# A change to a kernel

A Trainium2 kernel in raw Bass. Each change is traced through the code before it is run; then its result is given, and at the end why.

## The inputs

The reference program's inputs, by name, type and shape:

~~~text
x: float32 [3125, 256]
src: int32 [50000]
dst: int32 [50000]
L0_gnn_thetas: float32 [3, 256, 256]
L0_gnn_phis: float32 [3, 256, 256]
L0_gnn_gammas: float32 [3, 256]
L0_gnn_betas: float32 [3, 256]
L0_mix_wq: float32 [256, 256]
L0_mix_bq: float32 [256]
L0_mix_wk: float32 [256, 256]
L0_mix_bk: float32 [256]
L0_mix_wv: float32 [256, 256]
L0_mix_bv: float32 [256]
L0_mix_wo: float32 [256, 256]
L0_mix_bo: float32 [256]
L0_ffn_gamma: float32 [256]
L0_ffn_beta: float32 [256]
L0_ffn_Wr: float32 [256, 8]
L0_ffn_br: float32 [8]
L0_ffn_W1: float32 [8, 256, 512]
L0_ffn_b1: float32 [8, 512]
L0_ffn_W2: float32 [8, 512, 256]
L0_ffn_b2: float32 [8, 256]
~~~

## The kernel

This version passes the check below. Parts that the changes do not touch are left out, as marked.

~~~python
from contextlib import ExitStack
import numpy as np
import concourse.bass as bass
from concourse import mybir
F32 = mybir.dt.float32
F16 = mybir.dt.float16
I32 = mybir.dt.int32
U32 = mybir.dt.uint32
ALU = mybir.AluOpType
ACT = mybir.ActivationFunctionType
AX_X = mybir.AxisListType.X
RMAX = bass.bass_isa.ReduceOp.max
P = 128
N = 3125
D = 256
H2 = D // P
NT = -(-N // P)
# ... lines 18 to 26 left out
LAYERS = 3
MID = NP // 2
ROWS = NP + 1
K = 8
WIN = 56 * K
NW = -(-(NE + NE // P + 2 * NT) // WIN)
NEG = -3.0e38
# ... lines 34 to 39 left out
U = 5
def build(nc, t, out):
    ctx = ExitStack()
    with ctx:
# ... lines 44 to 46 left out
        def sem(name):
            phase_sems.append(nc.alloc_semaphore(name=name))
            return phase_sems[-1]
# ... lines 50 to 69 left out
        table_dram = dram("table_dram", (NW, P, WIN), I32)
        tile_dram = dram("tile_dram", (NW, WIN), I32)
# ... lines 72 to 74 left out
        a_rows = [dram(f"a_rows{l}", (ROWS, D)) for l in range(LAYERS)]
        def flat(ap):
            return ap.rearrange("p a b -> p (a b)")
        held = ctx.enter_context(nc.semaphore("held"))
        def hold(eng, semaphore, value):
            eng.wait_ge(semaphore, value)
            eng.sem_inc(held, 1)
# ... lines 82 to 84 left out
        rowid = sb("rowid", [P, NT], I32)
        nodeid = sb("nodeid", [P, NT], I32)
        xin = sb("xin", [P, NT, D + 1])
        nwin = sb("nwin", [1, 1], I32)
        nstep = sb("nstep", [1, P], I32)
# ... lines 90 to 99 left out
        rank_i = sb2("rank_i", [P, NT], I32)
        q_h = sb2("q_h", [P, NT], F16)
        with ExitStack() as c1:
# ... lines 103 to 105 left out
            src_r = sb1("src_r", [100, q4, EB], I32)
            dst_r = sb1("dst_r", [100, q4, EB], I32)
            lo_i = sb1("lo_i", [100, q4, EB], I32)
            hi_i = sb1("hi_i", [100, q4, EB], I32)
# ... lines 110 to 136 left out
            iota_i = sb1("iota_i", [P, NT], I32)
# ... lines 138 to 141 left out
            tq_i = sb1("tq_i", [P, 2, NT], I32)
            tq_f = sb1("tq_f", [P, 2, NT])
            idv = sb1("idv", [P, NT], I32)
# ... lines 145 to 152 left out
            small_i = sb1("small_i", [1, 2], I32)
# ... lines 154 to 164 left out
            with nc.Block() as block:
                @block.gpsimd
                def _(pool):
# ... lines 168 to 172 left out
                    pool.iota(wf[:], [[WIN // K, P]], base=0, channel_multiplier=0,
# ... lines 174 to 245 left out
                def _(act):
                    act.sem_inc(hist_used, 2)
# ... lines 248 to 256 left out
                def _(dve):
                    count = [0]
                    def step(ins, made=None):
                        ins.then_inc(dve1, 1)
                        count[0] += 1
                        dve.wait_ge(dve1, count[0])
                        if made is not None:
                            dve.sem_inc(made, 1)
# ... lines 265 to 292 left out
                    dve.tensor_copy(xin[:, :, D:D + 1].bitcast(I32), idv[:].unsqueeze(2))
                    dve.wait_ge(hist_used, NC + 2)
                    step(dve.tensor_copy(chunk_sum[:, :, 1:NS + 1], within[:, :, SB, :].rearrange("p s t -> p t s")))
                    step(dve.tensor_tensor_scan(flat(chunk_pre[:]), flat(not_first_c[:]), flat(chunk_sum[:]), 0.0,
# ... lines 297 to 306 left out
                    dve.sem_inc(bins_made, 1)
# ... lines 308 to 312 left out
                    dve.sem_inc(earlier_made, 1)
                    for g in range(1, U):
                        step(dve.tensor_tensor(bins_before[:, g], bins_before[:, g - 1], bins_upto[:, U - 1, g - 1, :],
                                               ALU.add))
                        dve.sem_inc(earlier_made, 1)
# ... lines 318 to 335 left out
                    dve.sem_inc(tmax_ready, 1)
# ... lines 337 to 345 left out
                    spw = WIN // K
                    step(dve.tensor_scalar(small[:, 0:1], slotbase[0:1, NT:NT + 1], float(K - 1), None, ALU.add))
                    step(dve.tensor_copy(small_i[:, 0:1], small[:, 0:1]))
                    step(dve.tensor_scalar(small_i[:, 1:2], small_i[:, 0:1], K.bit_length() - 1, None,
# ... lines 350 to 358 left out
        with ExitStack() as c3:
# ... lines 360 to 377 left out
            tab_i = sb3("tab_i", [P, WIN], I32)
            gnum_i = sb3("gnum_i", [WIN // 4, 4], I32)
# ... lines 380 to 382 left out
            tof = sb3("tof", [WIN // 4, 4], I32)
# ... lines 384 to 402 left out
            with nc.Block() as block:
                @block.gpsimd
                def _(pool):
# ... lines 406 to 412 left out
                    pool.iota(pad_row[:, :, D:D + 1].bitcast(I32).rearrange("p a o -> p (a o)"), [[P, 2]], base=N,
                              channel_multiplier=1).then_inc(made2, 1)
                    for h in range(NT):
                        pool.indirect_dma_start(
                            x_perm, bass.IndirectOffsetOnAxis(ap=rank_i[:, h:h + 1].bitcast(U32), axis=0),
# ... lines 418 to 421 left out
                def _(sp):
                    windows = sp.value_load(nwin[0:1, 0:1], min_val=1, max_val=NW)
                    with sp.Fori(0, windows) as w:
                        with sp.Fori(0, NC // 2) as j:
                            for i in range(2):
                                hold(sp, lot_ready, w * NC + 2 * j + i + 1)
                                sp.dma_start(lo_bc[i][:], lo_dram[bass.ds((2 * j + i) * (CB * EB), CB * EB)]
                                             .partition_broadcast(P)).then_inc(lo_loaded[i], 16)
                        hold(sp, table_made, w + 1)
# ... lines 431 to 434 left out
                        hold(sp, table_stored, w * 32 + 32)
# ... lines 436 to 470 left out
                        def step(c, i, fronts, loads):
                            cc = w * NC + c
                            def tables(qd):
                                if qd % 3 == 0:
                                    pe.wait_ge(ohq_ready, cc * 2 + qd // 3 + 1)
                                for b in range(4 * qd, 4 * qd + 4):
                                    pe.wait_ge(ohg_ready, cc * CB + b + 1)
                                    pe.matmul(ps[7][:, 0:WIN], ohq[i][:, b, :], ohg[b % RG][:], start=False, stop=False,
                                              skip_group_check=True).then_inc(hot_used, 1)
                            if fronts:
                                front(cc + 2, c + 2, i, tables)
                            else:
                                for qd in range(QD):
                                    tables(qd)
# ... lines 485 to 506 left out
                        def step(c, i, fronts, loads):
                            cc = w * NC + c
                            act.wait_ge(gq_ready, cc + 1)
                            for hb in range(2):
                                b0, b1 = (0, 12) if hb == 0 else (12, CB)
                                for b in range(b0, b1):
                                    ins = act.activation(far[hb][:, b - b0, :], iota[0:EB, 0:P], ACT.Abs,
                                                         bias=gq[i][:, b, 1:2], scale=-1.0)
                                ins.then_inc(far_ready, 1)
                                act.wait_ge(far_ready, cc * 2 + hb + 1)
                                act.wait_ge(hot_used, cc * CB + hot0 - 2 * CB + b1)
                                act.activation(ohq[i][:, b0:b1, :], far[hb][:, 0:b1 - b0, :], ACT.Relu, bias=1.0,
                                               scale=-1.0).then_inc(ohq_ready, 1)
                        chunk_steps(act, step)
                @block.vector
                def _(dve):
# ... lines 523 to 528 left out
                    dve.sem_inc(lot_ready, 2)
                    dve.sem_inc(r_read, 2)
                    dve.sem_inc(hot_used, hot0)
# ... lines 532 to 537 left out
                    dve.sem_inc(win_read, 1)
# ... lines 539 to 569 left out
                            dve.wait_ge(r_read, cc + 3)
                            for hb in range(2):
                                ins = dve.tensor_reduce(gq[i][:, hb * (CB // 2):(hb + 1) * (CB // 2), :], rm[hb][:],
                                                        AX_X, ALU.add)
                            ins.then_inc(gq_ready, 1)
                        def step(c, i, fronts, loads):
                            cc = w * NC + c
                            dve.wait_ge(gq_ready, cc + 1)
                            for qd in range(QD):
                                if fronts:
                                    mask(cc + 2, qd)
                                for b in range(4 * qd, 4 * qd + 4):
                                    dve.wait_ge(hot_used, cc * CB + b + 1 - RG + hot0)
                                    dve.tensor_scalar(ohg[b % RG][:], iota[0:EB, :], gq[i][:, b, 0:1],
                                                      dv_e[:, bass.ds(c * CB + b, 1)], ALU.is_equal, ALU.mult
                                                      ).then_inc(ohg_ready, 1)
                            if loads:
                                one_hots(c + 3, 1 - i)
                            if fronts:
                                dve.wait_ge(ohq_ready, cc * 2 + 2)
                                pick(cc + 2, c + 2, i)
                        for c in range(3):
                            one_hots(c, c % 2)
                            if c < 2:
                                for qd in range(QD):
                                    mask(w * NC + c, qd)
                                pick(w * NC + c, c, c)
                        chunk_steps(dve, step)
                        dve.wait_ge(win_done, w + 1)
                        dve.tensor_scalar(tab_i[:], ps[7][:, 0:WIN], float(MID), None, ALU.add).then_inc(win_read, 1)
                        dve.tensor_tensor(tcmp[:], slotbase[0:WIN // 4, 1:NT].unsqueeze(1).broadcast_to([WIN // 4, 4, NT - 1]),
                                          gnum[:].unsqueeze(2).broadcast_to([WIN // 4, 4, NT - 1]),
                                          ALU.is_le).then_inc(table_chain, 1)
                        dve.wait_ge(table_chain, w * 2 + 1)
                        dve.tensor_reduce(tsum[:], tcmp[:], AX_X, ALU.add).then_inc(table_chain, 1)
                        dve.wait_ge(table_chain, w * 2 + 2)
                        dve.tensor_scalar(wshift[:], wshift[:], float(WIN), None, ALU.add)
                        dve.tensor_scalar(gnum[:], gnum[:], float(WIN), None, ALU.add)
                        dve.tensor_scalar(tof[:], tsum[:], float(D), None, ALU.mult).then_inc(table_made, 1)
                        dve.wait_ge(table_made, w + 1)
        c2.close()
        end_phase()
        c4 = ExitStack()
        ctx.callback(c4.close)
        def sb4(name, shape, dt=F32):
            return c4.enter_context(nc.sbuf_tensor(name, shape, dt))
        cR = ExitStack()
        ctx.callback(cR.close)
        def sbr(name, shape, dt=F32):
            return cR.enter_context(nc.sbuf_tensor(name, shape, dt, side="right"))
        w_ab = sbr("w_ab", [P, LAYERS, H2, 2 * D])
        b_rows = sbr("b_rows", [P, NT, D])
# ... lines 622 to 628 stand in the diff
        tab = sbr("tab", [P, WIN], I32)
        tiles_of = sbr("tiles_of", [1, WIN], I32)
        best = sbr("best", [P, NT * D])
        first_step = sbr("first_step", [1, P], I32)
        issued = sbr("issued", [1, P], I32)
        def tile_loop(eng, body, last=None):
            for k in range(U):
                body(0, k, False)
            with eng.Fori(1, NT // U - (last is not None)) as i:
                for k in range(U):
                    body(i, k, True)
            if last is not None:
                for k in range(U):
                    last(NT // U - 1, k)
        def flat(ap):
            return ap.rearrange("p a b -> p (a b)")
        def group_loop(eng, body):
            body(0, False)
            with eng.Fori(1, NT // U) as i:
                body(i, True)
# ... lines 649 to 685 stand in the diff
            def __init__(self, l, take_tile):
                self.l, self.take_tile = l, take_tile
                self.xs_ready, self.b_ready, self.b_read = (sem(f"{s}_{l}") for s in ("xs_ready", "b_ready", "b_read"))
            def tensor(self, pe):
                def body(i, k, again):
                    pe.wait_ge(self.xs_ready, i * U + k + 1)
                    if again:
                        pe.wait_ge(self.b_read, (i - 1) * U + k + 1)
                    for h in range(H2):
                        mm = pe.matmul(ps[k][:, 0:D], xs[k][:, h, :], w_ab[:, self.l, h, D:2 * D], start=h == 0,
                                       stop=h == 1)
                    mm.then_inc(self.b_ready, 1)
                tile_loop(pe, body)
                pe.wait_ge(self.b_read, NT)
            def scalar(self, act):
                def body(i, again):
                    for k in range(U):
                        if again:
                            act.wait_ge(self.b_ready, (i - 1) * U + k + 1)
                        self.take_tile(i * U + k, k).then_inc(self.xs_ready, 1)
                    for k in range(U):
                        act.wait_ge(self.b_ready, i * U + k + 1)
                        act.copy(flat(b_rows[:, bass.ds(i * U + k, 1), :]), ps[k][:, 0:D]).then_inc(self.b_read, 1)
                group_loop(act, body)
        c5 = ExitStack()
        cR.callback(c5.close)
        def sb5(name, shape, dt=F32):
            return c5.enter_context(nc.sbuf_tensor(name, shape, dt, side="right"))
        QC = 400
        NQ = NP // QC
        w_kv = sb5("w_kv", [P, H2, 2 * D])
        w_q = sb5("w_q", [P, H2, D])
        w_o = sb5("w_o", [P, H2, D])
        b_kv = sb5("b_kv", [1, 2 * D])
        b_q = sb5("b_q", [P, H2])
        nb_q = sb5("nb_q", [P, H2])
        b_o = sb5("b_o", [P, H2])
        same = sb5("same", [P, P])
        kv_bd = sb5("kv_bd", [P, H2, P])
        ks_bd = sb5("ks_bd", [P, H2, P])
        ks_col = sb5("ks_col", [P, H2])
        ones_row = sb5("ones_row", [1, P])
        q_pos = sb5("q_pos", [P, H2, QC])
        q_exp = sb5("q_exp", [P, H2, QC])
        den = sb5("den", [P, H2, QC])
        quot = sb5("quot", [P, H2, QC])
        k_pos = [sb5(f"k_pos{k}", [P, D]) for k in range(U)]
        k_exp = [sb5(f"k_exp{k}", [P, D]) for k in range(U)]
        vf = [sb5(f"vf{k}", [P, H2, P + 1]) for k in range(U)]
        loaded3, x_loaded, neg_made, neg_stored = sem("loaded3"), sem("x_loaded"), sem("neg_made"), sem("neg_stored")
        w_sub, w_turned, w_copied = sem("w_sub"), sem("w_turned"), sem("w_copied")
        dve3, norm_ready, x_turned, x_copied = sem("dve3"), sem("norm_ready"), sem("x_turned"), sem("x_copied")
        var_ready, std_ready = sem("var_ready"), sem("std_ready")
        LOADS3 = 16 * (10 + 2 * LAYERS)
        with ExitStack() as c6:
# ... lines 741 to 748 left out
            stats = sb6("stats", [P, NT, 6])
            mv = sb6("mv", [P, NT, 2])
            rstd = sb6("rstd", [P, NT])
            with nc.Block() as block:
                @block.sync
                def _(sp):
# ... lines 755 to 775 left out
                    for l in range(LAYERS):
                        sp.dma_start(a_rows[l][MID:MID + 1, :], neg_row[:]).then_inc(neg_stored, 16)
# ... lines 778 to 780 left out
                def _(pe):
# ... lines 782 to 792 left out
                    def body(i, k, again):
                        pe.wait_ge(norm_ready, i * U + k + 1)
                        if again:
                            pe.wait_ge(x_copied, (i - 1) * U + k + 1)
                        for h in range(H2):
                            mm = pe.transpose(ps[k][:, h * P:(h + 1) * P], xr[k][:, h * P:(h + 1) * P], ident[:])
                        mm.then_inc(x_turned, 1)
                    tile_loop(pe, body)
                @block.scalar
                def _(act):
# ... lines 803 to 809 left out
                    def body(i, k, again):
                        act.wait_ge(x_turned, i * U + k + 1)
                        act.copy(f_t[:, :, bass.ds((i * U + k) * P, P)],
                                 ps[k][:, 0:D].rearrange("p (h q) -> p h q", h=H2)).then_inc(x_copied, 1)
                    tile_loop(act, body)
                @block.vector
                def _(dve):
                    dve.memset(neg_row[:], NEG).then_inc(neg_made, 1)
# ... lines 818 to 821 left out
                    ids = xin[:, :, D:D + 1].bitcast(I32).rearrange("p t o -> p (t o)")
                    dve.tensor_copy(rowid[:], ids)
# ... lines 824 to 826 left out
                    for n in range(NT):
                        dve.bn_stats(stats[:, n, :], xin[:, n, 0:D])
# ... lines 829 to 832 left out
                    for n in range(NT):
                        ins = dve.bn_aggr(mv[:, n, :], stats[:, n, :])
# ... lines 835 to 846 left out
                    def body(i, k, again):
                        n = i * U + k
                        if again:
                            dve.wait_ge(x_turned, (i - 1) * U + k + 1)
                        dve.tensor_scalar(xr[k][:], flat(xin[:, bass.ds(n, 1), 0:D]),
                                          flat(mv[:, bass.ds(n, 1), 0:1]), rstd[:, bass.ds(n, 1)],
                                          ALU.subtract, ALU.mult).then_inc(norm_ready, 1)
                    tile_loop(dve, body)
        rows0 = ProjectRows(0)
        with nc.Block() as block:
            @block.scalar
            def _(act):
                def body(i, k, again):
                    if again:
                        act.wait_ge(rows0.a_ready, (i - 1) * U + k + 1)
                    act.copy(xs[k][:], f_t[:, :, bass.ds((i * U + k) * P, P)]).then_inc(rows0.in_ready, 1)
                tile_loop(act, body)
# ... lines 864 to 867 left out
        HK = K // 2
        class Attention:
            def __init__(self):
                (self.in_ready, self.kv_ready, self.kv_read, self.k_neg, self.k_done, self.kv_used, self.kv_sum,
# ... lines 872 to 876 left out
            def tensor(self, pe):
                def kv_body(i, again, last=False):
                    for k in range(U):
                        pe.wait_ge(self.in_ready, i * U + k + 1)
# ... lines 881 to 930 left out
            def scalar(self, act):
                def kv_body(i, again):
                    for k in range(U):
                        if again:
                            act.wait_ge(self.kv_ready, (i - 1) * U + k + 1)
                        act.copy(xs[k][:], f_t[:, :, bass.ds((i * U + k) * P, P)]).then_inc(self.in_ready, 1)
# ... lines 937 to 987 left out
        assert FIXED * K < -(-NE // P) and FIXED < WIN // K
        ALONE = 16
        assert ALONE + 4 * NQ < -(-NE // (P * K)) and ALONE + 4 * NQ < WIN // K
        for l in range(LAYERS):
            first_set, tab_loaded, idx_set, used, win_over = (
                sem(f"{s}_{l}") for s in ("first_set", "tab_loaded", "idx_set", "used", "win_over"))
            landed = [gsem(f"landed{k}_{l}") for k in range(K)]
# ... lines 995 to 999 left out
            with nc.Block() as block:
# ... lines 1001 to 1008 left out
                    if l == 0:
                        attention.scalar(act)
                @block.sync
                def _(sp):
                    windows = sp.value_load(nwin[0:1, 0:1], min_val=1, max_val=NW)
                    with sp.Fori(0, windows) as w:
                        hold(sp, win_over, w + 1)
                        sp.dma_start(tab[:], table_dram[bass.ds(w, 1)].rearrange("o p g -> (o p) g")
                                     ).then_inc(tab_loaded, 16)
                        sp.dma_start(tiles_of[:], tile_dram[bass.ds(w, 1)]).then_inc(tab_loaded, 16)
                @block.gpsimd
                def _(pool):
                    windows = pool.value_load(nwin[0:1, 0:1], min_val=1, max_val=NW)
                    pool.wait_ge(first_set, 1)
                    pool.wait_ge(tab_loaded, 32)
                    for s in range(FIXED * K):
                        pool.wait_ge(used, s + 1)
                        pool.indirect_dma_start(
                            ring[s % K][:], None, a_rows[l],
                            bass.IndirectOffsetOnAxis(ap=tab[:, s:s + 1].bitcast(U32), axis=0)
                        ).then_inc(landed[s % K], 16)
                    pool.sem_inc(idx_set, 2 * FIXED)
                    with pool.Fori(0, windows) as w:
                        hold(pool, tab_loaded, w * 32 + 32)
                        steps = pool.value_load(nstep[0:1, bass.ds(w, 1)], min_val=1, max_val=WIN // K)
                        done = pool.value_load(issued[0:1, bass.ds(w, 1)], min_val=0, max_val=FIXED)
                        with pool.Fori(done, steps) as c:
                            gc = w * (WIN // K) + c
                            for h in range(2):
                                hold(pool, used, gc * K + (h + 1) * HK)
                                pool.tensor_copy(slot_idx[h][:], tab[:, bass.ds(c * K + h * HK, HK)]
                                                 ).then_inc(idx_set, 1)
                                hold(pool, idx_set, gc * 2 + h + 1)
                                for k in range(HK):
                                    pool.indirect_dma_start(
                                        ring[h * HK + k][:], None, a_rows[l],
                                        bass.IndirectOffsetOnAxis(ap=slot_idx[h][:, k:k + 1].bitcast(U32), axis=0)
                                    ).then_inc(landed[h * HK + k], 16)
                @block.vector
                def _(dve):
                    windows = dve.value_load(nwin[0:1, 0:1], min_val=1, max_val=NW)
                    def gather_step(w, c):
                        gc = w * (WIN // K) + c
                        _, offs = nc.values_load_multi_w_load_instructions(
                            tiles_of[0:1, bass.ds(c * K, K)], engines=[mybir.EngineType.DVE],
                            min_val=0, max_val=(NT - 1) * D)
                        for k in range(K):
                            m = best[:, bass.ds(offs[k], D)]
                            dve.wait_ge(landed[k], gc * 16 + 16)
                            dve.wait_ge(used, gc * K + K + k)
                            dve.tensor_tensor(m, m, ring[k][:], ALU.max).then_inc(used, 1)
                    dve.memset(first_step[:, 0:1], ALONE + 4 * NQ if l == 0 else 0)
# ... lines 1061 to 1069 stand in the diff
                            gather_step(0, c)
                        def chunk(i, again):
                            for s in range(4):
                                gather_step(0, ALONE + i * 4 + s)
                                if s % 2 == 0:
                                    attention.divide(dve, i, s // 2, again)
                        chunk(0, False)
                        with dve.Fori(1, NQ) as i:
                            chunk(i, True)
                    with dve.Fori(0, windows) as w:
                        dve.wait_ge(tab_loaded, w * 32 + 32)
                        steps = dve.value_load(nstep[0:1, bass.ds(w, 1)], min_val=1, max_val=WIN // K)
                        done = dve.value_load(first_step[0:1, bass.ds(w, 1)], min_val=0, max_val=ALONE + 4 * NQ)
                        with dve.Fori(done, steps) as c:
                            gather_step(w, c)
                        dve.sem_inc(win_over, 1)
            if l == 0:
                c5.close()
                agg_t = sb4("agg_t", [P, H2, NP])
                st = [sbr(f"st{k}", [P, D]) for k in range(U)]
            sum_ready, sum_turned, agg_copied, dve5 = (
                sem(f"{s}_{l}") for s in ("sum_ready", "sum_turned", "agg_copied", "dve5"))
            bn_ready, bvar_ready, bstd_ready = (sem(f"{s}_{l}") for s in ("bn_ready", "bvar_ready", "bstd_ready"))
            bstats = sb4(f"bstats_{l}", [P, H2, 7, 6])
            bmv = sb4(f"bmv_{l}", [P, H2, 2])
            scale = sb4(f"scale_{l}", [P, H2])
            shift = sb4(f"shift_{l}", [P, H2])
            rows = ProjectRows(l + 1) if l + 1 < LAYERS else None
            def apply_norm(n, k, scale=scale, shift=shift):
                for h in range(H2):
                    ins = nc.scalar.activation(xs[k][:, h, :], agg_t[:, h, bass.ds(n * P, P)], ACT.Relu,
                                               bias=shift[:, h:h + 1], scale=scale[:, h:h + 1])
                return ins
            if rows is None:
                before, ones = sb4("before", [P, P]), sb4("ones", [P, P])
                iota_e, iota_j = sb4("iota_e", [P, EXPERTS]), sb4("iota_j", [P, 64])
                regions = sb4("regions", [1, U * EXPERTS])
                w_r, b_r = sb4("w_r", [P, H2, EXPERTS]), sb4("b_r", [P, EXPERTS])
                made5, small_loaded = sem("made5"), sem("small_loaded")
            with nc.Block() as block:
                @block.tensor
                def _(pe):
                    def body(i, k, again):
                        pe.wait_ge(sum_ready, i * U + k + 1)
                        if again:
                            pe.wait_ge(agg_copied, (i - 1) * U + k + 1)
                        for h in range(H2):
                            mm = pe.transpose(ps[k][:, h * P:(h + 1) * P], st[k][:, h * P:(h + 1) * P], ident[:])
                        mm.then_inc(sum_turned, 1)
                    tile_loop(pe, body)
                    pe.wait_ge(agg_copied, NT)
                    if rows:
                        rows.tensor(pe)
                @block.scalar
                def _(act):
                    def body(i, k, again):
                        act.wait_ge(sum_turned, i * U + k + 1)
                        act.activation(agg_t[:, :, bass.ds((i * U + k) * P, P)],
                                       ps[k][:, 0:D].rearrange("p (h q) -> p h q", h=H2), ACT.Relu
                                       ).then_inc(agg_copied, 1)
                    tile_loop(act, body)
                    act.wait_ge(bvar_ready, 1)
                    act.activation(scale[:], scale[:], ACT.Sqrt).then_inc(bstd_ready, 1)
                    act.wait_ge(bn_ready, 1)
                    def body(i, k, again):
                        if again:
                            act.wait_ge(rows.a_ready, (i - 1) * U + k + 1)
                        apply_norm(i * U + k, k).then_inc(rows.in_ready, 1)
                    if rows:
# ... lines 1139 to 1161 stand in the diff
                    dve.tensor_scalar(scale[:], bmv[:, :, 1], EPS, None, ALU.add).then_inc(bvar_ready, 1)
                    dve.wait_ge(bstd_ready, 1)
                    step(dve.reciprocal(scale[:], scale[:]))
                    step(dve.tensor_tensor(scale[:], scale[:], bn_w[:, 0, l, :], ALU.mult))
                    step(dve.tensor_tensor(shift[:], bmv[:, :, 0], scale[:], ALU.mult))
                    dve.tensor_tensor(shift[:], bn_w[:, 1, l, :], shift[:], ALU.subtract).then_inc(bn_ready, 1)
                    if rows:
                        rows.vector(dve)
                if rows:
                    block.gpsimd(rows.gpsimd)
                else:
                    @block.gpsimd
                    def _(pool):
                        pool.memset(before[:], 1.0).then_inc(made5, 1)
                        pool.memset(ones[:], 1.0).then_inc(made5, 1)
                        pool.wait_ge(made5, 2)
                        pool.affine_select(out=before[:], in_=before[:], compare_op=ALU.is_gt, fill=0.0, base=0,
                                           pattern=[[1, P]], channel_multiplier=-1).then_inc(made5, 1)
                        pool.iota(iota_e[:], [[1, EXPERTS]], base=0, channel_multiplier=0,
                                  allow_small_or_imprecise_dtypes=True).then_inc(made5, 1)
                        pool.iota(iota_j[:], [[1, 64]], base=0, channel_multiplier=0,
                                  allow_small_or_imprecise_dtypes=True).then_inc(made5, 1)
                        pool.iota(regions[:], [[0, U], [NP, EXPERTS]], base=0, channel_multiplier=0,
                                  allow_small_or_imprecise_dtypes=True).then_inc(made5, 1)
                        pool.wait_ge(made5, 6)
                    @block.sync
                    def _(sp):
                        sp.dma_start(w_r[:], t["L0_ffn_Wr"].rearrange("(h p) e -> p h e", p=P)).then_inc(small_loaded, 16)
                        sp.dma_start(b_r[:], t["L0_ffn_br"].partition_broadcast(P)).then_inc(small_loaded, 16)
                        for col, name in ((gam, "L0_ffn_gamma"), (bet, "L0_ffn_beta")):
                            sp.dma_start(col[:], t[name].rearrange("(h p) -> p h", p=P), allow_slow_non_contiguous=True
                                         ).then_inc(small_loaded, 16)
                        sp.wait_ge(small_loaded, 64)
            if rows is not None:
                end_phase()
        added = [gsem(f"added{k}") for k in range(2)]
        SUMS = [(NT + 1) // 2, NT // 2]
        def send_sum(pool, n):
            r = P if n < NT - 1 else LAST
            pool.indirect_dma_start(
                acc, bass.IndirectOffsetOnAxis(ap=nodeid[0:r, n:n + 1].bitcast(U32), axis=0),
                xin[0:r, n, 0:D], None).then_inc(added[n % 2], 16)
        cR.close()
        ET = (2 * N) // P + EXPERTS
        JOBS = 64
        REGION = NT
        INITS = 3
        HC = HID // P
        GU = NT // U
        YB, ZB = 3, 2
        c9 = ExitStack()
        ctx.callback(c9.close)
# ... lines 1214 to 1219 left out
        expert_of = sb9("expert_of", [1, JOBS], I32)
        tile_at = sb9("tile_at", [1, JOBS], I32)
        before_i = sb9("before_i", [1, 3, JOBS], I32)
        expert_f = sb9("expert_f", [P, JOBS])
        npairs = sb9("npairs", [1, 1], I32)
        w_loaded, sent = sem("w_loaded"), gsem("sent")
        with ExitStack() as c10:
# ... lines 1227 to 1235 left out
            idx8 = sb10("idx8", [P, U, 8], U32)
# ... lines 1237 to 1246 left out
            place = sb10("place", [P, GU, 2, U], I32)
            place_f = sb10("place_f", [P, 2, U])
            cnt_i = sb10("cnt_i", [P, 2, EXPERTS], I32)
# ... lines 1250 to 1256 left out
            jp_i = sb10("jp_i", [1, 2], I32)
# ... lines 1258 to 1267 left out
            with nc.Block() as block:
                @block.sync
                def _(sp):
# ... lines 1271 to 1273 left out
                    sp.dma_start(flat(b1[:]), t["L0_ffn_b1"].rearrange("e o -> (e o)").partition_broadcast(P)
                                 ).then_inc(w_loaded, 16)
                    sp.dma_start(flat(b2[:]), t["L0_ffn_b2"].rearrange("e o -> (e o)").partition_broadcast(P)
# ... lines 1277 to 1279 left out
                def _(pool):
# ... lines 1281 to 1284 left out
                    for g in range(GU):
                        pool.wait_ge(placed, g + 1)
                        for k in range(U):
                            n = g * U + k
                            r = P if n < NT - 1 else LAST
                            for i in range(2):
                                pool.indirect_dma_start(
                                    xb_dram, bass.IndirectOffsetOnAxis(ap=place[0:r, g, i, k:k + 1].bitcast(U32), axis=0),
# ... lines 1293 to 1295 left out
                def _(pe):
# ... lines 1297 to 1325 left out
                    def count(g):
# ... lines 1327 to 1329 left out
                        pe.matmul(ps[6][:, c0:c0 + w], before[:], flat(b[:]), start=True, stop=False,
                                  skip_group_check=True)
                        for s in range(1, U):
                            pe.matmul(ps[6][:, c0 + s * EXPERTS:c0 + w], ones[:], flat(b[:, 0:U - s, :]), start=False,
# ... lines 1334 to 1381 left out
                def _(dve):
                    made = [0]
                    def step(ins):
                        ins.then_inc(dve6, 1)
                        made[0] += 1
                        dve.wait_ge(dve6, made[0])
# ... lines 1388 to 1418 left out
                    def route(g):
# ... lines 1420 to 1426 left out
                        dve.sem_inc(logit_read, 1)
# ... lines 1428 to 1444 left out
                        dve.sem_inc(both_ready, 1)
                        step(dve.tensor_reduce(csum[:], both[g % 2][:].rearrange("p k e -> p e k"), AX_X, ALU.add))
                        step(dve.tensor_tensor(cum[(g + 1) % 2][:], cum[g % 2][:], csum[:], ALU.add))
                        if g == GU - 1:
                            dve.sem_inc(total_ready, 1)
                    def dispatch(g):
# ... lines 1451 to 1465 left out
                        dve.sem_inc(placed, 1)
# ... lines 1467 to 1483 left out
                    step(dve.tensor_copy(xb[:, :, D:D + 1].bitcast(I32), nodeid[:].unsqueeze(2)))
# ... lines 1485 to 1513 left out
        with ExitStack() as c11:
# ... lines 1515 to 1523 left out
            yid = ring2("yid", [P, 1], I32)
            share = ring2("share", [P, 1])
            w_of = c11.enter_context(nc.sbuf_tensor("w_of", [P, JOBS], F32))
            id_of = c11.enter_context(nc.sbuf_tensor("id_of", [P, JOBS], I32))
# ... lines 1528 to 1546 left out
            with nc.Block() as block:
                @block.sync
                def _(sp):
                    def load(j, k):
                        if not isinstance(j, int) or j >= 2:
                            hold(sp, xt_turned, j - 1)
                            hold(sp, taken, j - 1)
                        row = sp.value_load(tile_at[0:1, bass.ds(j, 1)], min_val=0, max_val=EXPERTS * REGION)
                        sp.dma_start(row5[k][:], xb_dram[bass.ds(row * P, P), :]).then_inc(row_loaded[k], 16)
                    def step(j, k):
                        load(j + 4, k)
# ... lines 1558 to 1561 left out
                    for k in range(2):
                        hold(sp, row_loaded[k], pairs * 16 + 32)
                    for k in range(2):
                        hold(sp, added[k], pairs * 16 + 16 * SUMS[k])
# ... lines 1566 to 1568 left out
                def _(pool):
                    for n in range(INITS * U, NT):
                        send_sum(pool, n)
                    def step(j, k):
                        for i in range(2):
                            n = pool.value_load(before_i[0:1, i, bass.ds(j, 1)], min_val=0, max_val=JOBS)
                            hold(pool, added[i], n * 16 + 16 * SUMS[i])
                        hold(pool, y_done, j + 1)
                        pool.indirect_dma_start(
                            acc, bass.IndirectOffsetOnAxis(ap=yid[k][:].bitcast(U32), axis=0), yo[k][:], None,
                            compute_op=ALU.add).then_inc(added[k], 16)
# ... lines 1580 to 1596 left out
                    def step(j, k):
                        e_next, e = expert(pe, j + 2), expert(pe, j)
                        pe.wait_ge(h_done, j + 1)
                        past(pe, ht_ready, j - 1)
                        for h in range(HC):
                            mm = pe.transpose(ps[4 + k][:, h * P:(h + 1) * P], hg[k][:, h * P:(h + 1) * P], ident[:])
                        mm.then_inc(h_turned, 1)
                        hidden(j + 2, k, e_next)
                        turn_x(j + 3, 1 - k)
                        pe.wait_ge(ht_ready, j + 1)
                        past(pe, y_biased, j - 1)
                        for h in range(HC):
                            mm = pe.matmul(ps[6 + k][:, 0:D], ht[k][:, h, :],
                                           w2[:, bass.ds(e, 1), h, :].rearrange("p a o -> p (a o)"),
                                           start=h == 0, stop=h == HC - 1)
                        mm.then_inc(y_ready, 1)
# ... lines 1613 to 1619 left out
                def _(act):
# ... lines 1621 to 1624 left out
                    def step(j, k):
                        act.wait_ge(h_turned, j + 1)
                        past(act, y_ready, j - 1)
                        act.copy(flat(ht[k][:]), ps[4 + k][:, 0:HID]).then_inc(ht_ready, 1)
                        gelu(j + 2, k)
# ... lines 1630 to 1633 left out
                    for k in range(2):
                        hold(act, added[k], pairs * 16 + 16 * SUMS[k])
                    act.dma_start(out[HALF:N, :], acc[HALF:N, :]).then_inc(out_stored, 16)
                @block.vector
                def _(dve):
                    def take(j, k):
# ... lines 1640 to 1647 left out
                        dve.tensor_copy(id_of[:, bass.ds(j, 1)], row5[k][:, D:D + 1].bitcast(I32))
# ... lines 1649 to 1651 left out
                    def bias(j, k, e):
                        dve.wait_ge(h_ready, j + 1)
                        past(dve, h_done, j - 1)
                        dve.tensor_tensor(hb[k][:], ps[2 + k][:], flat(b1[:, bass.ds(e, 1), :]), ALU.add
                                          ).then_inc(h_biased, 1)
                    def step(j, k):
                        e_next, e = expert(dve, j + 2), expert(dve, j)
                        bias(j + 2, k, e_next)
                        take(j + 3, 1 - k)
                        dve.wait_ge(y_ready, j + 1)
                        dve.tensor_tensor(yb[k][:], ps[6 + k][:, 0:D], flat(b2[:, bass.ds(e, 1), :]), ALU.add
                                          ).then_inc(y_biased, 1)
                        if not isinstance(j, int) or j >= 2:
                            dve.wait_ge(added[k], (j - k) * 8 + 16 * SUMS[k])
                        dve.wait_ge(taken, j + 1)
                        dve.tensor_copy(yid[k][:], id_of[:, bass.ds(j, 1)])
                        dve.wait_ge(y_biased, j + 1)
                        dve.tensor_scalar(yo[k][:], yb[k][:], w_of[:, bass.ds(j, 1)], None, ALU.mult
                                          ).then_inc(y_done, 1)
# ... lines 1671 to 1691 left out
~~~

## The check

Each version is built for the chip and then run in the instruction-level simulator with its race detector on. The run must end, and the outputs must be finite and agree with the reference within bounds. A version can fail by a data race, a semaphore race, a deadlock, NaN or inf, wrong values, a read of memory that it has not written, or a refusal by the build. The simulator fills memory that was never written with NaN and refuses most reads of bytes that still belong to an earlier tile. The race detector takes semaphore waits and drains, with what follows from them, as order. Queue order serves between TensorE's matmuls and transposes, except in the row-tile case below; on another engine it does not order a compute instruction's write after an earlier compute instruction's read, whatever the distance. It also counts as data races, when nothing orders them, two engines on one PSUM bank and 32-partition quadrant, reads included; two matmuls from different row tiles of one tiling mode into one bank and quadrant; and two Pool instructions in which different Q7 cores both read or both write the same 16 partitions, the cores being counted from each operand's start partition. A wait on an engine's compute instruction covers its earlier compute instructions. Most reads of SBUF or PSUM bytes last written under another tensor's name are refused, padding included.

## Change 1, to the kernel above

~~~diff
--- before.py
+++ after.py
@@ -622,7 +622,6 @@
         f_t = sb4("f_t", [P, H2, NP])
         xs = [sb4(f"xs{k}", [P, H2, P]) for k in range(U)]
         a_st = [sbr(f"a_st{k}", [P, D]) for k in range(U)]
-        a_idx = [sbr(f"a_idx{k}", [P, 1], I32) for k in range(U)]
         bn_w = sb4("bn_w", [P, 2, LAYERS, H2])
         ring = [sbr(f"ring{k}", [P, D]) for k in range(K)]
         slot_idx = [sbr(f"slot_idx{h}", [P, K // 2], I32) for h in range(2)]
@@ -649,37 +648,34 @@
         class ProjectRows:
             def __init__(self, l):
                 self.l = l
-                self.in_ready, self.a_ready, self.a_staged, self.idx_ready = (
-                    sem(f"{s}_{l}") for s in ("in_ready", "a_ready", "a_staged", "idx_ready"))
+                self.in_ready, self.a_ready, self.a_staged, self.best_cleared = (
+                    sem(f"{s}_{l}") for s in ("in_ready", "a_ready", "a_staged", "best_cleared"))
                 self.stored_before = 16 * (NT // U) * l
                 self.a_stored = [gsem(f"a_stored{k}") for k in range(U)]
             def tensor(self, pe):
-                def body(i, k, again):
-                    pe.wait_ge(self.in_ready, i * U + k + 1)
-                    if again:
-                        pe.wait_ge(self.a_staged, (i - 1) * U + k + 1)
+                for n in range(NT):
+                    k = n % U
+                    pe.wait_ge(self.in_ready, n + 1)
+                    if n >= U:
+                        pe.wait_ge(self.a_staged, n - U + 1)
                     for h in range(H2):
                         mm = pe.matmul(ps[k][:, 0:D], xs[k][:, h, :], w_ab[:, self.l, h, 0:D], start=h == 0, stop=h == 1)
                     mm.then_inc(self.a_ready, 1)
-                tile_loop(pe, body)
             def vector(self, dve):
-                def body(i, k, again):
-                    dve.wait_ge(self.a_ready, i * U + k + 1)
-                    if again:
-                        dve.wait_ge(self.a_stored[k], self.stored_before + i * 16)
+                for n in range(NT):
+                    k = n % U
+                    dve.wait_ge(self.a_ready, n + 1)
+                    if n >= U:
+                        dve.wait_ge(self.a_stored[k], self.stored_before + n // U * 16)
                     dve.tensor_copy(a_st[k][:], ps[k][:, 0:D]).then_inc(self.a_staged, 1)
-                tile_loop(dve, body)
+                dve.memset(best[:], NEG).then_inc(self.best_cleared, 1)
+                dve.wait_ge(self.best_cleared, 1)
             def gpsimd(self, pool):
-                def body(i, k, again):
-                    if again:
-                        hold(pool, self.a_stored[k], self.stored_before + i * 16)
-                    pool.tensor_copy(a_idx[k][:], rowid[:, bass.ds(i * U + k, 1)]).then_inc(self.idx_ready, 1)
-                    hold(pool, self.idx_ready, i * U + k + 1)
-                    hold(pool, self.a_staged, i * U + k + 1)
+                for n in range(NT):
+                    pool.wait_ge(self.a_staged, n + 1)
                     pool.indirect_dma_start(
-                        a_rows[self.l], bass.IndirectOffsetOnAxis(ap=a_idx[k][:].bitcast(U32), axis=0),
-                        a_st[k][:], None).then_inc(self.a_stored[k], 16)
-                tile_loop(pool, body)
+                        a_rows[self.l], bass.IndirectOffsetOnAxis(ap=rowid[:, n:n + 1].bitcast(U32), axis=0),
+                        a_st[n % U][:], None).then_inc(self.a_stored[n % U], 16)
                 for k in range(U):
                     pool.wait_ge(self.a_stored[k], self.stored_before + 16 * (NT // U))
         class ProjectNodes:
@@ -1061,9 +1057,8 @@
                     dve.memset(first_step[:, 1:P], 0)
                     dve.memset(issued[:, 1:P], 0)
                     dve.memset(issued[:, 0:1], FIXED).then_inc(first_set, 1)
-                    dve.memset(best[:], NEG).then_inc(used, K)
+                    dve.sem_inc(used, K)
                     dve.sem_inc(win_over, 1)
-                    dve.wait_ge(used, K)
                     if l == 0:
                         dve.wait_ge(tab_loaded, 32)
                         with dve.Fori(0, ALONE) as c:
@@ -1139,23 +1134,26 @@
                         tile_loop(act, body)
                 @block.vector
                 def _(dve):
-                    def body(i, k, again):
-                        if again:
-                            dve.wait_ge(sum_turned, (i - 1) * U + k + 1)
-                        n = i * U + k
-                        dve.tensor_tensor(st[k][:], best[:, bass.ds(n * D, D)], flat(b_rows[:, bass.ds(n, 1), :]),
-                                          ALU.add).then_inc(sum_ready, 1)
-                    tile_loop(dve, body)
-                    dve.wait_ge(agg_copied, NT)
                     count = [0]
                     def step(ins):
                         ins.then_inc(dve5, 1)
                         count[0] += 1
                         dve.wait_ge(dve5, count[0])
-                    for h in range(H2):
-                        for j in range(7):
+                    def stats(j):
+                        dve.wait_ge(agg_copied, min(4 * j + 4, NT))
+                        for h in range(H2):
                             ins = dve.bn_stats(bstats[:, h, j, :], agg_t[:, h, j * 512:min(j * 512 + 512, N)])
-                    step(ins)
+                        return ins
+                    for n in range(NT):
+                        k = n % U
+                        if n >= U:
+                            dve.wait_ge(sum_turned, n - U + 1)
+                        dve.tensor_tensor(st[k][:], best[:, n * D:(n + 1) * D], b_rows[:, n, :], ALU.add
+                                          ).then_inc(sum_ready, 1)
+                        if n >= 7 and n % 4 == 3:
+                            stats(n // 4 - 1)
+                    stats(5)
+                    step(stats(6))
                     for h in range(H2):
                         ins = dve.bn_aggr(bmv[:, h, :], flat(bstats[:, h]))
                     step(ins)
~~~

### Trace

1. Hunks in order.
- Buffers: `a_idx` (five [P,1] int32 tiles, right side) goes away.
- ProjectRows: `idx_ready` gives way to `best_cleared`. The tensor, vector and Pool loops become Python loops over NT = 25. The Pool DMA takes its offsets from `rowid[:, n:n + 1]`. A memset of `best` and a wait on `best_cleared` end the vector part.
- Gather block, DVE: `dve.memset(best[:], NEG).then_inc(used, K)` becomes `dve.sem_inc(used, K)`, and `dve.wait_ge(used, K)` is removed.
- Sum block, DVE: the loop is unrolled, and `bn_stats` on `agg_t` is interleaved through `stats(j)`, with waits on `agg_copied`.

2. ProjectRows on TensorE. n = 0..4 wait only for `in_ready` n+1. n = 5 has k = 0 and waits for `a_staged` 1, the copy out of ps[0] by n = 0. n = 12 has k = 2 and waits for `a_staged` 8 (n = 7). n = 24 has k = 4 and waits for 20 (n = 19). The old form, (i-1)*5+k+1, gives the same numbers, so bank reuse stays ordered in both directions by `a_ready` and `a_staged`.

3. ProjectRows staging. Can `a_st[k]` be overwritten while its DMA still reads it? DVE n = 5 waits for `a_stored[0]` at stored_before + 16, n = 12 for `a_stored[2]` at +32, n = 24 for `a_stored[4]` at +64. Each is the full count of the previous DMA on that slot. Pool has dropped its own hold on `a_stored`, but its DMA n waits for `a_staged` n+1, and the DVE copy behind that increment had waited for DMA n-5. Two DMAs of one slot are therefore never in flight together, and the counts cannot mix. The final Pool waits ask for stored_before + 80, which is five DMAs per slot.

4. The new offset operand. `rowid` is [P, NT] int32 and its column is [128,1], the shape that `tab[:, s:s + 1].bitcast(U32)` already has in the same call. `dve.tensor_copy(rowid[:], ids)` writes it in an earlier block, and the former Pool copy read it in this same position. With `a_idx` and `idx_ready` gone, no printed line still names them.

5. Where is `best` cleared for each layer? rows0 clears it before layer 0. Layers 1 and 2 get it from `rows.vector(dve)` at the end of the sum blocks of layers 0 and 1. Layer 2 has no rows, and no later gather needs them. `best` comes from cR before any of this, so its name and bytes exist. The memset follows reads of `best` in the same DVE stream, which queue order does not protect. However, `stats(6)` waits for `agg_copied` at min(28, 25) = 25, which follows `sum_turned` 25 and thus `sum_ready` 25, the last read of `best`. The write-after-read is closed. `dve.wait_ge(self.best_cleared, 1)` covers the write before the block ends, ahead of the next gather.

6. Sum loop. n = 5 waits for `sum_turned` 1, n = 24 for 20. `stats` is called at n = 7, 11, 15, 19, 23 with j = 0, 1, 2, 3, 4, then 5 and 6 follow. Chunk j covers columns 512j to 512j+511, tiles 4j to 4j+3. The waits are 4, 8, 12, 16, 20, 24 and 25, and j = 6 covers 3072:3125 in tile 24. Could this block forever? At n = 7, eight `sum_ready` increments are already issued while `agg_copied` 4 needs only tiles 0..3. At n = 23 it needs tiles 0..19. No cycle forms. ScalarE writes other columns of `agg_t` meanwhile. `step(stats(6))` waits on the last `bn_stats`, which covers the earlier ones before `bn_aggr`.

7. Gather block, `used`. `dve.sem_inc(used, K)` gives 8. Pool's waits 1..8 are met by that increment alone. DVE's k = 0 of step 0 waits for 8, k = 1 for 9, and so on, from 9 on each met by the previous max. The ring slots need nothing else at the start, since their readers sit in earlier blocks. All increments of `used` come from DVE, the `sem_inc` first.

8. What else did the removed pair order? Before it stand memsets of `first_step[:, 0:1]` and `first_step[:, 1:P]`, without semaphores, and the two `issued` memsets, the last with `first_set`. Formerly the memset of `best` incremented `used` on completion and DVE waited for K, which covered all earlier DVE instructions, `first_step` among them. `first_set` is waited on by Pool only, which protects `issued` and not DVE's later read.

9. Who reads `first_step`? `done = dve.value_load(first_step[0:1, bass.ds(w, 1)], ...)` in the window loop. For l = 0 the ALONE steps and the chunks come first. Their waits on `used` beyond 8 name `tensor_tensor` instructions issued after the memsets, so those memsets are covered.

10. For l = 1 the `if l == 0` body is absent. The stream is: memset `first_step[:, 0:1]`, memset `first_step[:, 1:P]`, the `issued` memsets, `sem_inc(used, 8)`, `sem_inc(win_over, 1)`, then w = 0: `wait_ge(tab_loaded, 32)`, load of nstep, load of `first_step[0:1, 0]`. The only wait on this path is `tab_loaded`. It comes from SP DMAs that held on `win_over` 1, and that value comes from a bare `dve.sem_inc`.

11. Does that bare increment carry the completion of the memsets? The Trainium skill's PSUM page classes semaphore ops as sequencer-only: earlier engine instructions need only be dispatched, and a trailing increment of this kind is no completion signal. The chain win_over → SP → tab_loaded → DVE therefore does not include the memset's completion. The VectorE page adds that the pipeline drain does not make a same-engine read after write safe without a semaphore. The kernel's own `step` helper waits on an attached increment before it issues `sem_inc(made, 1)`, which fits that reading. No edge is left between writing `first_step[0, 0]` and loading it, in layer 1 and again in layer 2. A two-microsecond DMA probably hides it in time, so values would likely be right, but the detector goes by order.

12. Could the Pool path close it? Pool waits for `first_set` and starts gathers that raise `landed`, but DVE reads `landed` only inside `gather_step`, after the load of `first_step`. It comes too late.

13. Weighing. Projection staging, the clearing of `best`, and the statistics chunks all hold. The one open place is the `first_step` memset against DVE's `value_load` in layers 1 and 2, left unordered by the removal of the wait on `used`. The forecast is a data race. The remaining doubt is whether the detector takes the `sem_inc(win_over, 1)` chain, or something inside the loop or load helper, as covering the memset.

Verdict before the run: it fails with a data race (chance of passing: 23 in 100).

### Result

The version failed with a data race.

~~~text
RaceCondition: Single-core race (core 0)
READ(first_step) without proper synchronization with prior op WRITE(first_step) which is DVE instruction #1470, but this READ is only synchronized with DVE instructions through #1469.
Prior Instruction I-11427 : DVE Memset out=[dt.int32@first_step_set:[[128, 1], [1, 1]]] mode=Const constant=0 
Current Instruction I-11459 : DVE TensorLoad out=[R[DVE_tmp_load_first_step_11456]] in=[dt.int32@first_step_set:R[DVE_tmp_11457][[128, 1], [1, 1]], dt.int32@first_step_set:R[DVE_tpb_base_hi][[128, 1], [1, 1]]] 
~~~

## Trying a fix

Steps 10 and 11 found this fault. The writer I-11427, DVE #1470, is the `first_step[:, 0:1]` memset; the reader I-11459 is the later `value_load`, ordered only through #1469. A DVE wait on `first_set` must cover both `first_step` memsets, leaving `best` cleared earlier.

~~~diff
--- before.py
+++ after.py
@@ -1058,4 +1058,5 @@
                     dve.memset(issued[:, 1:P], 0)
                     dve.memset(issued[:, 0:1], FIXED).then_inc(first_set, 1)
+                    dve.wait_ge(first_set, 1)
                     dve.sem_inc(used, K)
                     dve.sem_inc(win_over, 1)
~~~

The `first_set` increment is attached to the last of the four memsets, so DVE's own wait covers both writes of `first_step` before any load. The count is 1 per layer and each layer has its own semaphore, so nothing can block. No space changes. The remaining risk is a second fault hidden behind the first, such as the bare `sem_inc(used, K)` or the interleaved statistics; both trace clean, so a pass is likely. Chance of passing: 89 in 100.

The patched version passed the check.

The run confirms that the wait on `first_set` closes the race and that no second fault showed; the patched version was not run on a chip. The patch cures the fault. It keeps the whole change and adds one order: `used` and `win_over` are now raised only after the four memsets complete, so SP's first table load of each layer cannot start before them.

## Why change 1 failed

The Trainium skill's PSUM page decides the case: a sequencer increment may fire before dispatched work completes. Before the change, `dve.wait_ge(used, K)` waited on an increment attached to the later memset of `best`, and so covered the `first_step` writes.

On a chip nothing guarantees the order either, and with a stale layer 0 value in layer 1 DVE would start its gather loop at step 48 and wait on `landed` for a count that Pool, itself waiting for `used` 9, never reaches: a hang. The intervening DMA probably hides this; not run.

The trace in hindsight. The forecast was right. Steps 8 to 11 decided it and hold. The result settles step 13's doubt: neither the chain through `win_over` and `tab_loaded` nor anything inside the load helper counts as covering the memset. The constant 0 fits step 9, which cleared layer 0. The same gap in layer 2 was not reached in the failing version; the patched version, with one wait on `first_set` per layer, passed.

To carry over. When a change moves an instruction that carried a `then_inc` and drops the same-engine wait on it, list every earlier read and write of that engine which the wait also covered, and trace each path to the next access that conflicts with it, including branches such as `l > 0` that skip the other waits. A bare `sem_inc` in its place does not vouch for those instructions.
